# A change to a kernel

A Trainium2 kernel in Tile. Each change is traced through the code before it is run; then its result is given, and at the end why.

## The inputs

From the reference program:

~~~python
kernel_name = 'mk_decoder_preln_d2_seqx_r4_004f61'
~~~

The reference program's inputs, by name, type and shape:

~~~text
x: float32 [32, 100, 256]
ctx_768: float32 [32, 361, 192]
mask_BxS2_bk0: bool [32, 361]
mask_1x1xSxS2_bk0: bool [1, 1, 100, 361]
L0_attn_w_qkv: float32 [256, 768]
L0_attn_w_proj: float32 [256, 256]
L0_xattn_ln_x_g: float32 [192]
L0_xattn_ln_x_b: float32 [192]
L0_xattn_ln_l_g: float32 [256]
L0_xattn_ln_l_b: float32 [256]
L0_xattn_qn_g: float32 [64]
L0_xattn_kn_g: float32 [64]
L0_xattn_Wq: float32 [256, 256]
L0_xattn_Wkv: float32 [512, 192]
L0_xattn_Wlkv: float32 [512, 256]
L0_xattn_Wo: float32 [256, 256]
L0_xattn_bo: float32 [256]
L0_ffn_in_proj_w: float32 [768, 256]
L0_ffn_in_proj_b: float32 [768]
L0_ffn_out_proj_w: float32 [256, 256]
L0_ffn_out_proj_b: float32 [256]
L0_ffn_gate_w: float32 [8, 256]
L0_ffn_gate_b: float32 [8]
L0_ffn_expert_w: float32 [8, 256, 256]
L0_ffn_expert_b: float32 [8, 256]
L0_ffn_ln1_w: float32 [256]
L0_ffn_ln1_b: float32 [256]
L0_ffn_ln2_w: float32 [256]
L0_ffn_ln2_b: float32 [256]
L1_attn_wq: float32 [256, 256]
L1_attn_bq: float32 [256]
L1_attn_wk: float32 [256, 256]
L1_attn_bk: float32 [256]
L1_attn_wv: float32 [256, 256]
L1_attn_bv: float32 [256]
L1_attn_wo: float32 [256, 256]
L1_attn_bo: float32 [256]
L1_attn_w1: float32 [16, 256]
L1_attn_b1: float32 [256]
L1_attn_w2: float32 [256, 16]
L1_attn_b2: float32 [16]
L1_attn_hadamard: float32 [8, 8]
L1_attn_rot: float32 [16, 8, 3]
L1_xattn_ln_gamma: float32 [256]
L1_xattn_ln_beta: float32 [256]
L1_xattn_Wq: float32 [256, 1024]
L1_xattn_Wkv: float32 [192, 2048]
L1_xattn_Wo: float32 [1024, 256]
L1_xattn_bo: float32 [256]
L1_ffn_shared_w1: float32 [1024, 256]
L1_ffn_shared_w2: float32 [256, 1024]
L1_ffn_experts_w1: float32 [8, 1024, 256]
L1_ffn_experts_w2: float32 [8, 256, 1024]
L1_ffn_gate_w: float32 [8, 256]
~~~

## The kernel

This version passes the check below. Parts that the changes do not touch are left out, as marked.

~~~python
from contextlib import ExitStack
import numpy as np
import concourse.bass as bass
import concourse.tile as tile
from concourse import mybir
from concourse.masks import make_identity
from concourse._compat import with_exitstack
F32 = mybir.dt.float32
U8 = mybir.dt.uint8
U32 = mybir.dt.uint32
I32 = mybir.dt.int32
AF = mybir.ActivationFunctionType
ALU = mybir.AluOpType
AX = mybir.AxisListType
P = 128
B, T, D = 32, 100, 256
S2, DC = 361, 192
G = 4
NG = B // G
GT = G * T
H = 16
XH = 4
E = 8
HID = 1024
NTOK = B * T
NCH = NTOK // 128
TILES = (2 * NTOK + E * 127) // 128
ROW = D + E + 1
BIG = 3.0e38
EPS = 1e-5
CCH = [(0, 128), (128, 128), (256, 105)]
# ... lines 32 to 41 left out
def places(names):
    at, out = 0, {}
# ... lines 44 to 48 left out
COL_AT, N_COLS = places(COLS)
@with_exitstack
def kernel_body(ctx: ExitStack, tc: tile.TileContext, io: dict, out: bass.AP):
    nc = tc.nc
    const = ctx.enter_context(tc.tile_pool(name="const", bufs=1))
    small = ctx.enter_context(tc.tile_pool(name="small", bufs=3))
# ... lines 55 to 58 left out
    def sc_tile():
        return psc.tile([P, 2, 512], F32, tag="sc", name="sc")
    def mm_tile():
        return pmm.tile([P, 512], F32, tag="mm", name="mm")
    def po_tile():
        return ppo.tile([P, 512], F32, tag="po", name="po")
    ident = const.tile([P, P], F32, name="ident")
    make_identity(nc, ident)
    neghalf = const.tile([P, G], F32, name="neghalf")
    nc.gpsimd.memset(neghalf, -0.5)
    half = const.tile([P, 8], F32, name="half")
    nc.gpsimd.memset(half, 0.5)
# ... lines 71 to 75 left out
    def row(name, n=T):
        a, b = ROW_AT[name]
        return rows[:n, a:b]
    def col(name, i=0, n=P):
        a, _ = COL_AT[name]
        return cols[:n, a + i : a + i + 1]
    def bc(ap, axis, n):
        ap = ap.unsqueeze(axis)
        shape = list(ap.shape)
        shape[axis] = n
        return ap.to_broadcast(shape)
    turn = [0]
    def evac(dst, src):
        turn[0] += 1
        if turn[0] % 2:
            nc.vector.tensor_copy(dst, src)
        else:
            nc.scalar.copy(dst, src)
    def evac_affine(dst, src, scale=None, bias=None):
        turn[0] += 1
        if turn[0] % 2 == 0:
            nc.scalar.activation(
                dst, src, AF.Identity, bias=0.0 if bias is None else bias,
                scale=1.0 if scale is None else scale,
            )
        elif scale is None:
            nc.vector.tensor_scalar(dst, src, bias, None, ALU.add)
        elif bias is None:
# ... lines 104 to 110 stand in the diff
        rs = small.tile([P, G], F32, tag="rs", name="rs")
# ... lines 112 to 118 stand in the diff
                dst[:, i, :], src[:, i, :], mv[:np_, i, 0:1], rs[:np_, i : i + 1],
                ALU.subtract, ALU.mult,
            )
    def transposed(dst, src, gain=None, bias=None, tiles=None):
        if tiles is None:
            ps = sc_tile()
            ps = [ps[:, 0, :], ps[:, 1, :]]
        else:
            ps = [tiles() for _ in range(2)]
        for c in range(2):
            for i in range(G):
                nc.tensor.transpose(
                    ps[c][:, i * T : (i + 1) * T], src[:, i, c * P : (c + 1) * P], ident[:T, :T]
                )
        for c in range(2):
            if gain is None:
                evac(dst[:, c, :], ps[c][:, :GT])
            else:
                evac_affine(dst[:, c, :], ps[c][:, :GT], col(gain, c), col(bias, c))
    def project(ps, lhsT, rhs):
        n = len(lhsT)
        for k in range(n):
            nc.tensor.matmul(ps, lhsT[k], rhs[k], start=(k == 0), stop=(k == n - 1))
    xpool_cm = tc.tile_pool(name="xp", bufs=1)
    xpool = xpool_cm.__enter__()
    xs = [xpool.tile([T, G, D], F32, tag=f"x{g}", name=f"x{g}") for g in range(NG)]
    def load_x(g):
        nc.sync.dma_start(xs[g], io["x"][g * G : (g + 1) * G].rearrange("b t d -> t b d"))
    wt_open = {}
    def open_weights(n, bufs=1):
# ... lines 149 to 152 left out
    def close_weights(n):
        wt_open.pop(n).__exit__(None, None, None)
    def weight(pool, name, k, n, p=P):
        t = pool.tile([p, k // p, n], F32, tag=name, name=name)
        nc.sync.dma_start(t, io[name].rearrange("(c p) n -> p c n", p=p))
        return t
    def plain(pool, name, shape):
        t = pool.tile(shape, F32, tag=name, name=name)
        nc.sync.dma_start(t, io[name])
# ... lines 162 to 171 left out
    def heads_attention(pool, w, wo, bias, norm, turn, res, fill):
        qTs, kTs, vas, exs, eTs, backs, oTs, turned_ = {}, {}, {}, {}, {}, {}, {}, {}
        def queries_or_keys(g, m):
            if m == 0:
                qTs[g] = pool.tile([P, 2, 2, GT], F32, tag="qT", name="qT")
                kTs[g] = pool.tile([P, 2, GT], F32, tag="kT", name="kT")
# ... lines 178 to 183 left out
            if m < 2:
                for e, keep in enumerate((col("even"), col("odd"))):
                    dst = qTs[g][:, e, c, :]
                    if e == 0:
                        nc.scalar.activation(
                            dst, ps[:, :GT], AF.Identity, scale=keep,
                            bias=0.0 if bias is None else qbias[:, c : c + 1],
# ... lines 191 to 209 left out
        def values(s):
            g, i = s // G, s % G
            va = pool.tile([T, H * 17 + 15], F32, tag="va17", name="va17", bufs=3)
# ... lines 213 to 228 left out
        def scores(s):
            g, i = s // G, s % G
            tok = slice(i * T, (i + 1) * T)
            both = [sc_tile() for _ in range(2)]
            for j in range(4):
                for r in range(4):
                    p0, c, e = 32 * r, j // 2, j % 2
                    nc.tensor.matmul(
                        both[r // 2][:T, r % 2, j * T : (j + 1) * T],
                        qTs[g][p0 : p0 + 32, e, c, tok], kTs[g][p0 : p0 + 32, c, tok],
                        start=True, stop=True,
                    )
            return both
# ... lines 242 to 248 left out
            nmx = small.tile([T, 8], F32, tag="nmx", name="nmx")
            nc.vector.tensor_reduce(nmx, sm, AX.X, ALU.max, negate=True)
            nc.gpsimd.tensor_tensor(sm, sm, bc(nmx, 2, T), ALU.add)
            ex = pool.tile([T, 8, T], F32, tag="ex", name="ex", bufs=4)
            nc.scalar.activation(ex, sm, AF.Exp, scale=0.25)
            exs[s, hf] = ex
        def turn_weights(s):
            for r in range(4):
                pt = mm_tile()
                for j in range(4):
                    nc.tensor.transpose(
                        pt[:T, j * T : (j + 1) * T], exs[s, r // 2][:, 4 * (r % 2) + j, :],
                        ident[:T, :T],
                    )
                eT = pool.tile([T, 4, T], F32, tag="eT", name="eT", bufs=6)
                dst = eT.rearrange("p j q -> p (j q)")
                if r == 2:
                    nc.vector.tensor_copy(dst, pt[:T, :GT])
                else:
                    nc.scalar.copy(dst, pt[:T, :GT])
                eTs[s, r] = eT
            exs.pop((s, 0)), exs.pop((s, 1))
        def sums(s):
            po = po_tile()
            for r in range(4):
                for j in range(4):
                    h0 = (8 * (j // 2) + 2 * r + j % 2) * 17
                    nc.tensor.matmul(
                        po[32 * j : 32 * j + 32, r * T : (r + 1) * T], vas[s][:, h0 : h0 + 32],
                        eTs[s, r][:, j, :], start=True, stop=True, tile_position=(0, 32 * j),
                    )
            back = pool.tile([P, GT], F32, tag="back", name="back")
            nc.scalar.copy(back, po[:, :GT])
            backs[s] = back
            vas.pop(s)
        def divided(s):
            pt = mm_tile()
# ... lines 286 to 289 left out
            p3 = pt[:T, :].rearrange("p (h d) -> p h d", d=32)
            rc = small.tile([T, H], F32, tag="rc", name="rc")
# ... lines 292 to 295 left out
        def turn_sums(s):
            pt = mm_tile()
# ... lines 298 to 303 left out
            oT = pool.tile([P, 2, T], F32, tag="oT", name="oT")
# ... lines 305 to 307 left out
        def output(s):
            oT = oTs.pop(s)
            ps = mm_tile()
            project(ps[:T, :D], [oT[:, k, :] for k in range(2)], [wo[:, k, :] for k in range(2)])
            res(s, ps[:T, :D])
        with tc.manual_schedule(engines={mybir.EngineType.PE}):
            normed = {0: norm(0)}
            turned_[0] = turn(0, normed.pop(0))
# ... lines 316 to 318 left out
            ps = scores(0)
            for hf in range(2):
                soften(0, hf, ps[hf])
            normed[1] = norm(1)
            for s in range(B + 1 + fill.steps):
                g, i = s // G + 1, s % G
                more = s + 1 < B
                if more:
                    ps = scores(s + 1)
                    soften(s + 1, 0, ps[0])
                if g < NG:
                    if i == 0:
                        turned_[g] = turn(g, normed.pop(g))
                    for m in ((0,), (1,), (2, 3), ())[i]:
                        queries_or_keys(g, m)
                if i == 2 and g + 1 < NG:
                    normed[g + 1] = norm(g + 1)
                fill(s, 0)
                if 1 <= s <= B:
# ... lines 338 to 340 left out
                if s < B:
                    turn_weights(s)
                fill(s, 1)
                if more:
                    values(s + 1)
                if 1 <= s <= B:
                    turn_sums(s - 1)
                if s < B:
                    sums(s)
                fill(s, 2)
                if 1 <= s <= B:
# ... lines 352 to 360 stand in the diff
            xn = pool.tile([T, G, D], F32, tag="xn", name="xn")
            layernorm(xn, xs[g], G)
            return xn
        def turn_group(g, xn):
            xT = pool.tile([P, 2, GT], F32, tag="xT", name="xT", bufs=3)
            transposed(xT, xn, tiles=mm_tile)
            return xT, xT
        def res(s, ps):
            xi = xs[s // G][:, s % G, :]
# ... lines 370 to 373 left out
        heads_attention(pool, a0_w, a0_wo, None, norm, turn_group, res, fill)
    close_weights(0)
    w2 = open_weights(2)
    f0_w = weight(w2, "f0_w", D, 768)
    f0_wo = weight(w2, "f0_wo", D, D)
    f0_wg = weight(w2, "f0_wg", D, E)
    f0_we = weight(w2, "f0_we", D, E * D)
    f0_eb = plain(w2, "f0_eb", [E, D])
    rope = plain(w2, "rope", [T, 2, D])
# ... lines 383 to 457 stand in the diff
            nc.vector.tensor_reduce(
                ss, sq.rearrange("p k (h d) -> p (k h) d", d=64), AX.X, ALU.add
            )
            rt = small.tile([P, 5 * XH], F32, tag="rt", name="rt")
            nc.gpsimd.tensor_tensor(
                rt, ss, half[:, 0:1].to_broadcast([P, 5 * XH]), ALU.pow
            )
            rn = small.tile([P, 5 * XH], F32, tag="rn", name="rn")
            nc.vector.tensor_scalar(rn, rt, 0.125, 1e-8, ALU.mult, ALU.max)
            nc.vector.reciprocal(rn, rn)
            kn_ = pool.tile([P, 5, D], F32, tag="kn", name="kn")
            nc.gpsimd.tensor_tensor(
# ... lines 470 to 546 stand in the diff
                [x0_wo[:, c, :] for c in range(2)],
            )
# ... lines 549 to 564 stand in the diff
        idf = small.tile([P, G, 2], F32, tag="idf", name="idf")
        hot = small.tile([P, 2, G, 8], F32, tag="hot", name="hot")
        for i in range(n):
            nc.vector.max(top[:np_, i, :], val[:, i, :])
            nc.vector.max_index(idx[:np_, i, :], top[:np_, i, :], val[:, i, :])
        nc.vector.tensor_copy(idf[:np_, :n, :], idx[:np_, :n, 0:2])
        for k in range(2):
            nc.vector.tensor_tensor(
                hot[:np_, k, :n, :], bc(iota8[:np_], 1, n),
                idf[:np_, :n, k : k + 1].to_broadcast([np_, n, 8]), ALU.is_equal,
# ... lines 575 to 578 left out
    a1_w = weight(w3, "a1_w", D, 768)
    a1_wo = weight(w3, "a1_wo", D, D)
    a1_w1 = w3.tile([P, 2, D], F32, name="a1_w1")
    nc.gpsimd.memset(a1_w1, 0.0)
    for r in range(4):
        for e in range(2):
            p0 = 32 * r + 16 * e
            nc.sync.dma_start(a1_w1[p0 : p0 + 16, e, :], io["a1_w1"])
# ... lines 587 to 594 left out
    with tc.tile_pool(name="f0", bufs=2) as pool:
        xls = {}
        def norm(g):
            xl = pool.tile([T, G, D], F32, tag="xl", name="xl", bufs=4)
            layernorm(xl, xs[g], G)
            xr = pool.tile([T, G, D], F32, tag="xr", name="xr", bufs=1)
            xw = pool.tile([T, G, D], F32, tag="xw", name="xw", bufs=1)
            nc.gpsimd.tensor_tensor(xr, xl, bc(rope[:, 0, :], 1, G), ALU.mult)
# ... lines 603 to 630 left out
        def gating(g):
# ... lines 632 to 645 left out
            nmx = small.tile([T, G], F32, tag="nmg", name="nmg")
# ... lines 647 to 649 left out
            sm = small.tile([T, G], F32, tag="smg", name="smg")
# ... lines 651 to 654 left out
            _, hot = top2(pool, gt, G, row("iota", P))
# ... lines 656 to 726 left out
        half = slice(64 * e, 64 * e + 64)
# ... lines 728 to 733 left out
    with tc.tile_pool(name="a1", bufs=2) as pool, tc.tile_pool(name="a1p", bufs=1) as fixed:
# ... lines 735 to 756 left out
        ps = mm_tile()
# ... lines 758 to 761 left out
            xn = pool.tile([T, G, D], F32, tag="xn", name="xn", bufs=1)
# ... lines 763 to 846 left out
        def head_sums(sq):
            ps = mm_tile()
            for q in range(4):
                for i in range(G):
                    nc.tensor.matmul(
                        ps[32 * i : 32 * i + 32, :T], a1_sum[:, q, :],
                        sq[:, q, i * T : (i + 1) * T], start=(q == 0), stop=(q == 3),
                        tile_position=(0, 32 * i),
                    )
            return ps
        def attend(g, qq, pk, mo):
# ... lines 858 to 869 left out
            one = pool.tile([P, T], F32, tag="one", name="one")
# ... lines 871 to 873 left out
            for i0 in range(0, G, 2):
                ps = sc_tile()
                for i in range(2):
                    p0 = 32 * (i0 + i)
# ... lines 878 to 890 left out
        for n, (g, m, r2) in enumerate(steps):
# ... lines 892 to 896 left out
            po = second(h1s)
# ... lines 898 to 907 left out
            if n % 8 == 7:
                pk = head_sums(sq)
                kk = pool.tile([P, T], F32, tag="kk", name="kk")
                evac(kk, pk[:, :T])
                ended = (g, qq, kk, groups.pop(g)[1])
# ... lines 913 to 915 left out
    def load_expert(e):
        w1 = w5.tile([P, 2, HID], F32, tag="w1", name="w1")
        nc.scalar.dma_start(w1, io["f1_w1"][e].rearrange("(c p) n -> p c n", p=P))
        w2 = w5.tile([P, 8, D], F32, tag="w2", name="w2")
        nc.scalar.dma_start(w2, io["f1_w2"][e].rearrange("(c p) n -> p c n", p=P))
        return w1, w2
# ... lines 922 to 925 left out
    with tc.tile_pool(name="x1", bufs=2) as pool, tc.tile_pool(name="x1p", bufs=1) as fixed:
        m8 = fixed.tile([T, S2], U8, name="m8")
        nc.sync.dma_start(m8, io["m1"])
        def context(b):
            cT = pool.tile([P, 2, S2], F32, tag="cT", name="cT", bufs=3)
            nc.sync.dma_start(cT[:, 0, :], io["ctxT"][b, 0:P])
            for e in range(2):
                nc.sync.dma_start(cT[64 * e : 64 * e + 64, 1, :], io["ctxT"][b, P:DC])
            return cT
        cTs = {b: context(b) for b in range(2)}
        empty = fixed.tile([P, ROW], F32, name="empty")
# ... lines 937 to 942 left out
            nc.sync.dma_start(sorted_dram[t * P : (t + 1) * P, :], empty)
        mb = fixed.tile([T, S2], F32, name="mb1")
        nc.gpsimd.tensor_scalar(mb, m8, -BIG, BIG, ALU.mult, ALU.add)
        m32 = fixed.tile([T, S2], F32, name="m32")
        nc.gpsimd.tensor_copy(m32, m8)
        some = fixed.tile([T, 2], F32, name="some")
        nc.vector.tensor_reduce(some[:, 0:1], m32, AX.X, ALU.max)
        nc.vector.reciprocal(some[:, 1:2], some[:, 0:1])
        valid = fixed.tile([T, 1], F32, name="valid")
# ... lines 952 to 959 stand in the diff
            transposed(lnT, ln, "x1_g", "x1_b")
            return lnT
        def queries(qT, lnT, m):
            ps = mm_tile()
            project(
                ps[:, :GT], [x1_wq[:, k, m * P : (m + 1) * P] for k in range(2)],
                [lnT[:, k, :] for k in range(2)],
            )
            nc.scalar.mul(qT[:, m, :], ps[:, :GT], -0.125)
        def query_tile():
            return pool.tile([P, 8, GT], F32, tag="qT", name="qT")
        def keys(u):
            b, q4 = u // 4, u % 4
            cT = cTs[b]
            kT = pool.tile([P, 2, S2], F32, tag="kT", name="kT", bufs=3)
            ps = [mm_tile() for _ in range(2)]
            for c in range(2):
                m = 2 * q4 + c
                nc.tensor.matmul(
                    ps[c][:, :S2], x1_wa[:, m * P : (m + 1) * P], cT[:, 0, :],
                    start=True, stop=False,
                )
            for c in range(2):
                half = slice(64 * c, 64 * c + 64)
                nc.tensor.matmul(
                    ps[c][:, :S2], x1_wbk[half, q4, :], cT[half, 1, :], start=False, stop=True
                )
            nc.scalar.copy(kT[:, 0, :], ps[0][:, :S2])
            nc.vector.tensor_copy(kT[:, 1, :], ps[1][:, :S2])
            return kT
        def values(vb, u, last):
            b, v0 = u // 4, 512 * (u % 4 // 2)
            cT = cTs[b]
            ps = [mm_tile() for _ in range(2)]
            if last:
                k0, kn = CCH[2]
                parts = [(slice(k0, k0 + kn), kn, v0 + 256 * e, 256) for e in range(2)]
            else:
                parts = [(slice(k0, k0 + kn), kn, v0, 512) for k0, kn in CCH[:2]]
            for e, (at, kn, c0, n) in enumerate(parts):
                nc.tensor.matmul(
                    ps[e][:kn, :n], cT[:, 0, at], x1_wa[:, 1024 + c0 : 1024 + c0 + n],
                    start=True, stop=False,
                )
            for e, (at, kn, c0, n) in enumerate(parts):
                half = slice(64 * e, 64 * e + 64)
# ... lines 1006 to 1009 left out
            for e, (at, kn, c0, n) in enumerate(parts):
                src = ps[e][:kn, :n].rearrange("p (h d) -> p h d", d=64)
                dst = vb[:kn, 2, 4 * e : 4 * e + 4, :] if last else vb[:kn, e, :, :]
# ... lines 1013 to 1016 left out
        def scores(u, c, ex, sm):
            q4, i = u % 4, u // 4 % G
            tok = slice(i * T, (i + 1) * T)
            qT, kT = qTs[u // 16], kTs[u]
            ps = sc_tile()
            for e in range(2):
                p0, m = 64 * e, 2 * q4 + c
                nc.tensor.matmul(
                    ps[:T, e, :S2], qT[p0 : p0 + 64, m, tok], kT[p0 : p0 + 64, c, :],
                    start=True, stop=True,
                )
            s = pool.tile([T, 2, S2], F32, tag="s", name="s")
            nmx = small.tile([T, 2], F32, tag="nmx", name="nmx")
            for e in range(2):
                nc.vector.tensor_tensor_reduce(
                    s[:, e, :], ps[:T, e, :S2], mb, 1.0, 3.4e38, ALU.add, ALU.min,
                    nmx[:, e : e + 1],
                )
                nc.scalar.activation(
                    ex[:, 2 * c + e, :], s[:, e, :], AF.Exp, bias=nmx[:, e : e + 1], scale=-1.0,
                    accum_out=sm[:, 2 * c + e : 2 * c + e + 1],
                )
        def divided(ex, sm):
            rc = small.tile([T, 4], F32, tag="rc4", name="rc4")
            nc.vector.reciprocal(rc, sm)
            nc.gpsimd.tensor_tensor(ex, ex, bc(rc, 2, S2), ALU.mult)
        def turn_weights(ex):
            eT = pool.tile([P, 3, 4, T], F32, tag="eT", name="eT")
            for k, (k0, kn) in enumerate(CCH):
                pt = mm_tile()
                for j in range(4):
                    nc.tensor.transpose(
                        pt[:kn, j * T : (j + 1) * T], ex[:, j, k0 : k0 + kn], ident[:T, :T]
                    )
                dst = eT[:kn, k].rearrange("p h t -> p (h t)")
                if k == 1:
                    nc.vector.tensor_copy(dst, pt[:kn, :GT])
                else:
                    nc.scalar.copy(dst, pt[:kn, :GT])
            return eT
        def sums(u, eT, vb, oT):
            q4 = u % 4
            po = po_tile()
            for m in range(2):
                for k, (k0, kn) in enumerate(CCH):
                    for e in range(2):
                        h = 2 * m + e
                        nc.tensor.matmul(
                            po[64 * e : 64 * e + 64, m * T : (m + 1) * T],
                            vb[:kn, k, 4 * (u % 2) + h, :], eT[:kn, k, h, :],
                            start=(k == 0), stop=(k == 2), tile_position=(0, 64 * e),
                        )
            nc.vector.tensor_copy(
                oT[:, 2 * q4 : 2 * q4 + 2, :].rearrange("p m t -> p (m t)"), po[:, : 2 * T]
            )
# ... lines 1072 to 1082 left out
                pool.tile([T, 4, S2], F32, tag="ex", name="ex", bufs=3),
                small.tile([T, 4], F32, tag="sm4", name="sm4"),
            )
        def value_tile():
            return pool.tile([P, 3, 8, 64], F32, tag="vb", name="vb", bufs=3)
        NU = 4 * B
        qTs, kTs, vbs, exs, eTs, oTs = {}, {}, {}, {}, {}, {}
        with tc.manual_schedule(engines={mybir.EngineType.PE}):
# ... lines 1091 to 1134 left out
                        oTs[u // 4] = pool.tile([P, 8, T], F32, tag="oT", name="oT")
# ... lines 1136 to 1151 left out
    with tc.tile_pool(name="f1r", bufs=1) as fixed:
# ... lines 1153 to 1168 left out
        with tc.tile_pool(name="f1s", bufs=2) as pool:
            wg = pool.tile([P, 2, E], F32, name="f1_wg", bufs=1)
            nc.scalar.dma_start(wg, io["f1_wg"].rearrange("(c p) n -> p c n", p=P))
            before = pool.tile([P, 2, P], F32, name="before", bufs=1)
# ... lines 1173 to 1193 left out
                mv = small.tile([P, G, 2], F32, tag="mv", name="mv")
                va = small.tile([P, G], F32, tag="va", name="va")
# ... lines 1196 to 1355 left out
        with tc.tile_pool(name="f1t", bufs=2) as pool:
            def first(t):
# ... lines 1358 to 1367 left out
                pt = mm_tile()
# ... lines 1369 to 1385 left out
            def second(t, xg, h, e):
                ps = sc_tile()
                hT = pool.tile([P, 8, P], F32, tag="hgT", name="hgT")
                for n in range(2):
                    for m in range(4):
                        nc.tensor.transpose(
                            ps[:, n, m * P : (m + 1) * P],
                            h[:, (4 * n + m) * P : (4 * n + m + 1) * P], ident,
                        )
                    evac(hT[:, 4 * n : 4 * n + 4, :].rearrange("p m t -> p (m t)"), ps[:, n, :])
                po = po_tile()
                project(
                    po[:, :D], [hT[:, m, :] for m in range(8)],
# ... lines 1399 to 1403 left out
                nc.vector.tensor_reduce(g, ge, AX.X, ALU.add)
                y = pool.tile([P, D], F32, tag="y", name="y", bufs=3)
                nc.vector.tensor_scalar(y, po[:, :D], g, None, ALU.mult)
                nc.gpsimd.indirect_dma_start(
                    acc_dram[:, :],
                    bass.IndirectOffsetOnAxis(
                        ap=xg[:, D + E : ROW].bitcast(U32), axis=0
# ... lines 1411 to 1416 left out
                if t + 1 < TILES:
                    ready = first(t + 1)
                second(t, *now)
    for n in range(0, NTOK, 640):
        nc.sync.dma_start(out[n : n + 640, :], acc_dram[n : n + 640, :])
    wx_cm.__exit__(None, None, None)
    close_weights(5)
def _columns(v, p=P):
# ... lines 1425 to 1430 stand in the diff
    f = np.float32
    pos = np.arange(T, dtype=f)[:, None]
    inv = (f(1.0) / f(10000.0) ** (np.arange(0, 16, 2, dtype=f) / f(16))).astype(f)
    ang = pos * inv[None, :]
    cos = np.tile(np.repeat(np.cos(ang), 2, axis=1), (1, H))
    sin = np.tile(np.repeat(np.sin(ang), 2, axis=1) * np.tile([-1.0, 1.0], 8), (1, H))
    rope = np.stack([cos, sin], axis=1).astype(f)
    causal = np.where(np.tril(np.ones((T, T), bool)), 0.0, -1e30).astype(f)
    even = ((np.arange(P) // 16) % 2 == 0).astype(f)
    row = {
        "x0_bo": a["L0_xattn_bo"], "f0_bv": a["L0_ffn_in_proj_b"][512:],
        "f0_bo": a["L0_ffn_out_proj_b"], "f0_ln1w": a["L0_ffn_ln1_w"],
        "f0_ln1b": a["L0_ffn_ln1_b"], "f0_ln2w": a["L0_ffn_ln2_w"], "f0_ln2b": a["L0_ffn_ln2_b"],
        "f0_gb": a["L0_ffn_gate_b"], "a1_bo": a["L1_attn_bo"],
# ... lines 1445 to 1451 stand in the diff
        "f0_bq": _columns(a["L0_ffn_in_proj_b"][:256]),
        "f0_bk": _columns(a["L0_ffn_in_proj_b"][256:512]),
        "a1_bq": _columns(a["L1_attn_bq"]), "a1_bk": _columns(a["L1_attn_bk"]),
        "a1_bv": _columns(a["L1_attn_bv"]), "a1_b1": _columns(a["L1_attn_b1"]), "x1_g": _columns(a["L1_xattn_ln_gamma"]),
        "x1_b": _columns(a["L1_xattn_ln_beta"]), "even": _columns(even),
        "odd": _columns(f(1) - even),
    }
    had = np.zeros((16, 16), f)
    had[:8, :8] = had[8:, 8:] = a["L1_attn_hadamard"]
    had32 = np.zeros((16, 32), f)
    had32[:, :16] = had
    rot = a["L1_attn_rot"][:, :4, 0].reshape(4, 4, 4)
    rot = np.repeat(rot.transpose(1, 0, 2).reshape(4, 16), 32, axis=0)
    im = np.zeros((P, P), f)
    total = np.zeros((P, 4, 2 * H), f)
# ... lines 1467 to 1471 left out
    sel = np.zeros((P, 2, 2 * H), f)
    for c in range(2):
        for p in range(P):
            sel[p, c, 8 * c + p // 16] = sel[p, c, H + 8 * c + p // 16] = 1.0
    return {
        "x": a["x"], "ctx": a["ctx_768"], "ctxT": a["ctx_768"].transpose(0, 2, 1),
        "m0": a["mask_BxS2_bk0"],
        "m1": a["mask_1x1xSxS2_bk0"].reshape(T, S2),
        "rows": np.concatenate([row[n] for n, _ in ROWS])[None, :],
# ... lines 1481 to 1488 stand in the diff
        "f0_eb": a["L0_ffn_expert_b"],
        "a1_w": np.concatenate([a["L1_attn_wq"], a["L1_attn_wk"], a["L1_attn_wv"]], axis=1),
        "a1_wo": a["L1_attn_wo"], "a1_w1": a["L1_attn_w1"], "a1_w2t": a["L1_attn_w2"].T,
        "a1_b2": a["L1_attn_b2"][:, None], "a1_had": had, "a1_hadT": np.tile(had32, (1, 4)),
        "a1_rot": rot, "a1_im": im, "a1_sum": total,
        "x1_wq": a["L1_xattn_Wq"], "x1_wkv": a["L1_xattn_Wkv"], "x1_wo": a["L1_xattn_Wo"],
        "f1_w1": np.concatenate(
            [a["L1_ffn_shared_w1"][None], a["L1_ffn_experts_w1"]]
        ).transpose(0, 2, 1),
        "f1_w2": np.concatenate(
# ... lines 1499 to 1502 left out
def kernel(**inputs):
# ... lines 1504 to 1506 left out
    arrays, io = {}, {}
    for name, v in _layout({k: np.asarray(v) for k, v in inputs.items()}).items():
        v = np.ascontiguousarray(v)
        arrays[f"in_{name}"] = v
        io[name] = nc.dram_tensor(
# ... lines 1512 to 1514 left out
    with tile.TileContext(nc) as tc:
        kernel_body(tc, io, out)
    r = run_bass_kernel_spmd(nc, [arrays], core_ids=[0])
    return r.results[0]["out_x"].reshape(B, T, D)
~~~

## The check

Each version is built for the chip and then run in the instruction-level simulator with its race detector on. The run must end, and the outputs must be finite and agree with the reference within bounds. A version can fail by a data race, a semaphore race, a deadlock, NaN or inf, wrong values, a read of memory that it has not written, or a refusal by the build. The simulator fills memory that was never written with NaN and refuses most reads of bytes that still belong to an earlier tile. Tile gives a tile its slot at its first write; tiles of one tag take their slots in the order in which the code first writes them, while other ready work may be reordered; a deadlock over slots is found when the kernel is built.

## Change 1, to the kernel above

~~~diff
--- before.py
+++ after.py
@@ -104,7 +104,7 @@
             nc.vector.tensor_scalar(dst, src, scale, None, ALU.mult)
         else:
             nc.vector.tensor_scalar(dst, src, scale, bias, ALU.mult, ALU.add)
-    def layernorm(dst, src, n, np_=T):
+    def layernorm(dst, src, n, np_=T, twice=False):
         st = small.tile([P, G, 6], F32, tag="st", name="st")
         mv = small.tile([P, G, 2], F32, tag="mv", name="mv")
         va = small.tile([P, G], F32, tag="va", name="va")
@@ -112,7 +112,12 @@
         for i in range(n):
             nc.vector.bn_stats(st[:np_, i, :], src[:, i, :])
             nc.vector.bn_aggr(mv[:np_, i, :], st[:np_, i, :])
-        nc.vector.tensor_scalar_add(va[:np_, :n], mv[:np_, :n, 1], EPS)
+        if twice:
+            nc.vector.tensor_scalar(
+                va[:np_, :n], mv[:np_, :n, 1], 1.0 + EPS, EPS * EPS, ALU.mult, ALU.add
+            )
+        else:
+            nc.vector.tensor_scalar_add(va[:np_, :n], mv[:np_, :n, 1], EPS)
         nc.gpsimd.tensor_tensor(rs[:np_, :n], va[:np_, :n], neghalf[:np_, :n], ALU.pow)
         for i in range(n):
             nc.vector.tensor_scalar(
@@ -352,9 +357,12 @@
                     output(s - 1)
                 fill(s, 3)
     w1 = open_weights(1)
-    x0_wq = weight(w1, "x0_wq", D, D)
-    x0_wkv = weight(w1, "x0_wkv", DC, 512, 96)
-    x0_wlkv = weight(w1, "x0_wlkv", D, 512)
+    x0_wa = w1.tile([P, 512], F32, name="x0_wa")
+    nc.sync.dma_start(x0_wa, io["x0_wkv"][0:P])
+    x0_wb = w1.tile([P, 512], F32, name="x0_wb")
+    for e in range(2):
+        nc.sync.dma_start(x0_wb[64 * e : 64 * e + 64], io["x0_wkv"][P:DC])
+    x0_wl = weight(w1, "x0_wl", D, 768)
     x0_wo = weight(w1, "x0_wo", D, D)
     with tc.tile_pool(name="a0", bufs=2) as pool:
         def norm(g):
@@ -383,75 +391,116 @@
     kch = CCH + [(S2, T)]
     NK = S2 + T
     with tc.tile_pool(name="x0", bufs=2) as pool, tc.tile_pool(name="x0p", bufs=1) as fixed:
-        cbuf, kbuf, vbuf = [], [], []
+        cbuf, kbuf, mbuf = [], [], []
         for n in range(3):
-            vb = fixed.tile([P, 4, XH, 65], F32, tag=f"vb{n}", name=f"vb{n}")
-            nc.gpsimd.memset(vb[:, :, :, 64:65], 1.0)
-            vbuf.append(vb)
-        for n in range(2):
             cb = fixed.tile([P, 3, DC], F32, tag=f"cb{n}", name=f"cb{n}")
             nc.gpsimd.memset(cb[96:128, 2, :], 0.0)
             kb = fixed.tile([P, 5, D], F32, tag=f"kb{n}", name=f"kb{n}")
             nc.gpsimd.memset(kb[96:128, 2:5, :], 0.0)
+            mb = fixed.tile([T, NK], F32, tag=f"mb{n}", name=f"mb{n}")
+            nc.gpsimd.memset(mb[:, S2:], 0.0)
             cbuf.append(cb)
             kbuf.append(kb)
+            mbuf.append(mb)
+        gains = fixed.tile([P, 1], F32, name="gains")
+        nc.vector.tensor_scalar(gains, col("x0_qg"), col("x0_kg"), -0.125, ALU.mult, ALU.mult)
         def latents(g):
-            lat = pool.tile([T, G, D], F32, tag="lat", name="lat", bufs=1)
-            layernorm(lat, xs[g], G)
             ln = pool.tile([T, G, D], F32, tag="ln", name="ln", bufs=1)
-            layernorm(ln, lat, G)
+            layernorm(ln, xs[g], G, twice=True)
+            return ln
+        def latents_turned(ln):
             lnT = pool.tile([P, 2, GT], F32, tag="lnT", name="lnT")
-            transposed(lnT, ln, "x0_lg", "x0_lb")
+            transposed(lnT, ln, "x0_lg", "x0_lb", tiles=mm_tile)
             return lnT
-        def keys(b, lnT):
+        cbs, cns, cTs, kbs, kns, vbs, kTs, exs, eTs, oTs = {}, {}, {}, {}, {}, {}, {}, {}, {}, {}
+        def context(b):
+            cb = cbuf[b % 3]
+            nc.sync.dma_start(
+                cb[:, 0:2, :], io["ctx"][b, 0:256].rearrange("(c p) d -> p c d", p=P)
+            )
+            nc.sync.dma_start(cb[:105, 2, :], io["ctx"][b, 256:S2])
+            cbs[b] = cb
+        def context_normed(b):
+            cn = pool.tile([P, 3, DC], F32, tag="cn", name="cn")
+            layernorm(cn, cbs.pop(b), 3, P)
+            cns[b] = cn
+        def context_turned(b):
+            cn = cns.pop(b)
+            cT = pool.tile([P, 2, S2], F32, tag="cT", name="cT")
+            for c in range(2):
+                pt = mm_tile()
+                for k, (k0, kn) in enumerate(CCH):
+                    if c == 0:
+                        nc.tensor.transpose(
+                            pt[:, k0 : k0 + kn], cn[:kn, k, 0:P], ident[:kn, :kn]
+                        )
+                        continue
+                    for e in range(2):
+                        nc.tensor.matmul(
+                            pt[64 * e : 64 * e + 64, k0 : k0 + kn], cn[:kn, k, P:DC],
+                            ident[:kn, :kn], start=True, stop=True, tile_position=(0, 64 * e),
+                        )
+                nc.scalar.activation(
+                    cT[:, c, :], pt[:, :S2], AF.Identity, bias=col("x0_xb", c),
+                    scale=col("x0_xg", c),
+                )
+            cTs[b] = cT
+        def keys_values(b):
+            cT = cTs[b]
+            kb = kbs[b] = kbuf[b % 3]
+            vb = vbs[b] = pool.tile([P, 4, D], F32, tag="vb", name="vb", bufs=4)
+            ps = [mm_tile() for _ in range(2)]
+            at = [slice(k0, k0 + kn) for k0, kn in CCH[:2]]
+            for n in range(2):
+                for j in range(2):
+                    k = (n + j) % 2
+                    nc.tensor.matmul(
+                        ps[j][:, k * D : (k + 1) * D], cT[:, 0, at[k]],
+                        x0_wa[:, j * D : (j + 1) * D], start=True, stop=False,
+                    )
+                for j in range(2):
+                    k = (n + j) % 2
+                    half = slice(64 * k, 64 * k + 64)
+                    nc.tensor.matmul(
+                        ps[j][:, k * D : (k + 1) * D], cT[half, 1, at[k]],
+                        x0_wb[half, j * D : (j + 1) * D], start=False, stop=True,
+                    )
+            nc.scalar.copy(kb[:, 0:2, :].rearrange("p k d -> p (k d)"), ps[0])
+            nc.vector.tensor_copy(vb[:, 0:2, :].rearrange("p k d -> p (k d)"), ps[1])
+        def keys_values_last(b):
+            cT, kb, vb = cTs.pop(b), kbs[b], vbs[b]
+            k0, kn = CCH[2]
+            at = slice(k0, k0 + kn)
+            ps = [mm_tile() for _ in range(2)]
+            for j in range(2):
+                nc.tensor.matmul(
+                    ps[j][:kn, :D], cT[:, 0, at], x0_wa[:, j * D : (j + 1) * D],
+                    start=True, stop=False,
+                )
+            for j in range(2):
+                half = slice(64 * j, 64 * j + 64)
+                nc.tensor.matmul(
+                    ps[j][:kn, :D], cT[half, 1, at], x0_wb[half, j * D : (j + 1) * D],
+                    start=False, stop=True,
+                )
+            nc.scalar.copy(kb[:kn, 2, :], ps[0][:kn, :D])
+            nc.vector.tensor_copy(vb[:kn, 2, :], ps[1][:kn, :D])
+        def own_keys_values(b):
+            kb, vb, lnT = kbs.pop(b), vbs[b], lnTs[b // G]
             i = b % G
             tok = slice(i * T, (i + 1) * T)
-            cb, kb, vb = cbuf[b % 2], kbuf[b % 2], vbuf[b % 3]
-            nc.sync.dma_start(
-                cb[:, 0:2, :], io["ctx"][b, 0:256].rearrange("(c p) d -> p c d", p=P)
-            )
-            nc.sync.dma_start(cb[:105, 2, :], io["ctx"][b, 256:S2])
-            m8 = pool.tile([T, S2], U8, tag="m8", name="m8")
-            nc.sync.dma_start(m8, io["m0"][b : b + 1].to_broadcast([T, S2]))
-            mb = pool.tile([T, NK], F32, tag="mb", name="mb")
-            nc.gpsimd.memset(mb[:, S2:], 0.0)
-            nc.gpsimd.tensor_scalar(mb[:, :S2], m8, BIG, -BIG, ALU.mult, ALU.add)
-            cn = pool.tile([P, 3, DC], F32, tag="cn", name="cn")
-            layernorm(cn, cb, 3, P)
-            pt = sc_tile()
-            for c in range(2):
-                for k, (k0, kn) in enumerate(CCH):
-                    nc.tensor.transpose(
-                        pt[:96, c, k0 : k0 + kn], cn[:kn, k, c * 96 : (c + 1) * 96],
-                        ident[:kn, :kn],
-                    )
-            cT = pool.tile([96, 2, S2], F32, tag="cT", name="cT")
-            for c in range(2):
-                evac_affine(
-                    cT[:, c, :], pt[:96, c, :S2], col("x0_xg", c, 96), col("x0_xb", c, 96)
-                )
-            for k, (k0, kn) in enumerate(kch):
-                ps = mm_tile()
-                if k < 3:
-                    project(
-                        ps[:kn, :], [cT[:, c, k0 : k0 + kn] for c in range(2)],
-                        [x0_wkv[:, c, :] for c in range(2)],
-                    )
-                else:
-                    project(
-                        ps[:kn, :], [lnT[:, c, tok] for c in range(2)],
-                        [x0_wlkv[:, c, :] for c in range(2)],
-                    )
-                nc.scalar.copy(kb[:kn, k, :], ps[:kn, 0:D])
-                nc.vector.tensor_copy(
-                    vb[:kn, k, :, 0:64], ps[:kn, D:512].rearrange("p (h d) -> p h d", d=64)
-                )
+            ps = mm_tile()
+            project(
+                ps[:T, :], [lnT[:, c, tok] for c in range(2)],
+                [x0_wl[:, c, 0:512] for c in range(2)],
+            )
+            nc.scalar.copy(kb[:T, 3:5, :].rearrange("p k d -> p (k d)"), ps[:T, :])
             ps = mm_tile()
             project(
                 ps[:T, :D], [lnT[:, c, tok] for c in range(2)],
-                [x0_wq[:, c, :] for c in range(2)],
-            )
-            nc.scalar.copy(kb[:T, 4, :], ps[:T, :D])
+                [x0_wl[:, c, 512:768] for c in range(2)],
+            )
+            nc.vector.tensor_copy(vb[:T, 3, :], ps[:T, :D])
             sq = pool.tile([P, 5, D], F32, tag="sq", name="sq", bufs=1)
             nc.scalar.activation(sq, kb, AF.Square)
             ss = small.tile([P, 5 * XH], F32, tag="ss", name="ss")
@@ -470,77 +519,101 @@
                 kn_.rearrange("p k (h d) -> p (k h) d", d=64),
                 kb.rearrange("p k (h d) -> p (k h) d", d=64), bc(rn, 2, 64), ALU.mult,
             )
-            return kn_, vb, mb
-        def weights(kn_, vb, mb):
-            kT = pool.tile([P, 2, NK], F32, tag="kT", name="kT")
-            for c in range(2):
-                pt = mm_tile()
-                for k, (k0, kn) in enumerate(kch):
-                    nc.tensor.transpose(
-                        pt[:, k0 : k0 + kn], kn_[:kn, k, c * P : (c + 1) * P],
-                        ident[:kn, :kn],
-                    )
-                evac_affine(kT[:, c, :], pt[:, :NK], scale=col("x0_kg"))
-            qT = pool.tile([P, 2, T], F32, tag="qT", name="qT")
+            kns[b] = kn_
+        def keys_turned(b, c):
+            if c == 0:
+                kTs[b] = [
+                    pool.tile([P, 2, NK], F32, tag="kT", name="kT"),
+                    pool.tile([P, 2, T], F32, tag="qT", name="qT"),
+                ]
+            kT, qT = kTs[b]
+            kn_ = kns[b]
+            pt = mm_tile()
+            for k, (k0, kn) in enumerate(kch):
+                nc.tensor.transpose(
+                    pt[:, k0 : k0 + kn], kn_[:kn, k, c * P : (c + 1) * P], ident[:kn, :kn]
+                )
+            if c == 0:
+                nc.scalar.copy(kT[:, c, :], pt[:, :NK])
+                return
+            nc.vector.tensor_copy(kT[:, c, :], pt[:, :NK])
             pt = mm_tile()
             for c in range(2):
                 nc.tensor.transpose(
-                    pt[:, c * T : (c + 1) * T], kn_[:T, 4, c * P : (c + 1) * P],
-                    ident[:T, :T],
+                    pt[:, c * T : (c + 1) * T], kn_[:T, 4, c * P : (c + 1) * P], ident[:T, :T]
                 )
             nc.vector.tensor_scalar(
-                qT.rearrange("p c t -> p (c t)"), pt[:, : 2 * T], col("x0_qg"), 0.125,
-                ALU.mult, ALU.mult,
-            )
-            ex = pool.tile([T, XH, NK], F32, tag="ex", name="ex")
+                qT.rearrange("p c t -> p (c t)"), pt[:, : 2 * T], gains, None, ALU.mult
+            )
+            kns.pop(b)
+        def mask(b):
+            m8 = pool.tile([T, S2], U8, tag="m8", name="m8")
+            nc.sync.dma_start(m8, io["m0"][b : b + 1].to_broadcast([T, S2]))
+            nc.gpsimd.tensor_scalar(mbuf[b % 3][:, :S2], m8, -BIG, BIG, ALU.mult, ALU.add)
+        def scores(b, c):
+            if c == 0:
+                exs[b] = (
+                    pool.tile([T, XH, NK], F32, tag="ex", name="ex"),
+                    small.tile([T, XH], F32, tag="sm4", name="sm4"),
+                )
+            ex, sm = exs[b]
+            kT, qT = kTs[b]
+            ps = sc_tile()
+            for e in range(2):
+                p0 = 64 * e
+                nc.tensor.matmul(
+                    ps[:T, e, :NK], qT[p0 : p0 + 64, c, :], kT[p0 : p0 + 64, c, :],
+                    start=True, stop=True,
+                )
+            s = pool.tile([T, 2, NK], F32, tag="s", name="s")
+            nmx = small.tile([T, 2], F32, tag="nmx", name="nmx")
+            for e in range(2):
+                nc.vector.tensor_tensor_reduce(
+                    s[:, e, :], ps[:T, e, :NK], mbuf[b % 3], 1.0, 3.4e38, ALU.add, ALU.min,
+                    nmx[:, e : e + 1],
+                )
+                nc.scalar.activation(
+                    ex[:, 2 * c + e, :], s[:, e, :], AF.Exp, bias=nmx[:, e : e + 1], scale=-1.0,
+                    accum_out=sm[:, 2 * c + e : 2 * c + e + 1],
+                )
+            if c == 1:
+                kTs.pop(b)
+                rc = small.tile([T, XH], F32, tag="rc4", name="rc4")
+                nc.vector.reciprocal(rc, sm)
+                nc.gpsimd.tensor_tensor(ex, ex, bc(rc, 2, NK), ALU.mult)
+        def turn_weights(b, k):
+            ex = exs[b][0]
+            if k == 0:
+                eTs[b] = pool.tile([P, 4, XH, T], F32, tag="eT", name="eT", bufs=1)
+            k0, kn = kch[k]
+            pt = mm_tile()
+            for h in range(XH):
+                nc.tensor.transpose(
+                    pt[:kn, h * T : (h + 1) * T], ex[:, h, k0 : k0 + kn], ident[:T, :T]
+                )
+            dst = eTs[b][:kn, k].rearrange("p h t -> p (h t)")
+            if k == 1:
+                nc.vector.tensor_copy(dst, pt[:kn, : XH * T])
+            else:
+                nc.scalar.copy(dst, pt[:kn, : XH * T])
+        def sums(b):
+            eT, vb = eTs.pop(b), vbs.pop(b)
+            exs.pop(b)
+            po = po_tile()
             for c in range(2):
-                ps = sc_tile()
-                for e in range(2):
-                    p0 = 64 * e
-                    nc.tensor.matmul(
-                        ps[:T, e, :NK], qT[p0 : p0 + 64, c, :], kT[p0 : p0 + 64, c, :],
-                        start=True, stop=True,
-                    )
-                s = pool.tile([T, 2, NK], F32, tag="s", name="s")
-                nc.vector.tensor_tensor(s, ps[:T, :, :NK], bc(mb, 1, 2), ALU.add)
-                nmx = small.tile([T, 2], F32, tag="nmx", name="nmx")
-                nc.vector.tensor_reduce(nmx, s, AX.X, ALU.max, negate=True)
-                for e in range(2):
-                    nc.scalar.activation(
-                        ex[:, 2 * c + e, :], s[:, e, :], AF.Exp, bias=nmx[:, e : e + 1]
-                    )
-            return ex, vb
-        def sums(b, ex, vb):
-            eT = pool.tile([P, 4, XH, T], F32, tag="eT", name="eT")
-            for k, (k0, kn) in enumerate(kch):
-                pt = mm_tile()
-                for h in range(XH):
-                    nc.tensor.transpose(
-                        pt[:kn, h * T : (h + 1) * T], ex[:, h, k0 : k0 + kn],
-                        ident[:T, :T],
-                    )
-                evac(eT[:kn, k].rearrange("p h t -> p (h t)"), pt[:kn, : XH * T])
-            po = po_tile()
-            for h in range(XH):
                 for k, (k0, kn) in enumerate(kch):
-                    nc.tensor.matmul(
-                        po[:T, h * 65 : (h + 1) * 65], eT[:kn, k, h, :], vb[:kn, k, h, :],
-                        start=(k == 0), stop=(k == 3),
-                    )
-            p3 = po[:T, : XH * 65].rearrange("p (h d) -> p h d", d=65)
-            rc = small.tile([T, XH], F32, tag="rc4", name="rc4")
-            nc.vector.reciprocal(rc, p3[:, :, 64])
-            o = pool.tile([T, XH, 64], F32, tag="o", name="o")
-            nc.vector.tensor_tensor(o, p3[:, :, 0:64], bc(rc, 2, 64), ALU.mult)
-            pt = mm_tile()
-            for c in range(2):
-                nc.tensor.transpose(
-                    pt[:, c * T : (c + 1) * T],
-                    o[:, 2 * c : 2 * c + 2, :].rearrange("p h d -> p (h d)"),
-                    ident[:T, :T],
-                )
+                    for e in range(2):
+                        h = 2 * c + e
+                        nc.tensor.matmul(
+                            po[64 * e : 64 * e + 64, c * T : (c + 1) * T],
+                            vb[:kn, k, h * 64 : (h + 1) * 64], eT[:kn, k, h, :],
+                            start=(k == 0), stop=(k == 3), tile_position=(0, 64 * e),
+                        )
             oT = pool.tile([P, 2, T], F32, tag="oT", name="oT")
-            evac(oT.rearrange("p c t -> p (c t)"), pt[:, : 2 * T])
+            nc.scalar.copy(oT.rearrange("p c t -> p (c t)"), po[:, : 2 * T])
+            oTs[b] = oT
+        def output(b):
+            oT = oTs.pop(b)
             ps = mm_tile()
             project(
                 ps[:T, :D], [oT[:, c, :] for c in range(2)],
@@ -549,16 +622,39 @@
             xi = xs[b // G][:, b % G, :]
             nc.vector.tensor_tensor(xi, xi, ps[:T, :D], ALU.add)
             nc.gpsimd.tensor_tensor(xi, xi, row("x0_bo"), ALU.add)
-        normed, weighed = {}, {}
-        for n in range(B + 2):
-            if n < B:
-                if n % G == 0:
-                    lnT = latents(n // G)
-                normed[n] = keys(n, lnT)
-            if 1 <= n <= B:
-                weighed[n - 1] = weights(*normed.pop(n - 1))
-            if n >= 2:
-                sums(n - 2, *weighed.pop(n - 2))
+        lns, lnTs = {}, {}
+        def at(b, f, *args):
+            if 0 <= b < B:
+                f(b, *args)
+        with tc.manual_schedule(engines={mybir.EngineType.PE}):
+            for b in range(2):
+                context(b)
+            lns[0] = latents(0)
+            context_normed(0)
+            lnTs[0] = latents_turned(lns.pop(0))
+            for n in range(-4, B + 1):
+                at(n + 6, context)
+                g = (n + 5) // G
+                if (n + 5) % G == 2 and g + 1 < NG:
+                    lns[g + 1] = latents(g + 1)
+                at(n + 2, mask)
+                at(n + 5, context_normed)
+                at(n + 1, scores, 0)
+                at(n + 3, keys_values)
+                at(n + 1, scores, 1)
+                at(n + 2, keys_turned, 0)
+                at(n + 3, keys_values_last)
+                for k in range(2):
+                    at(n, turn_weights, k)
+                at(n + 3, own_keys_values)
+                for k in range(2, 4):
+                    at(n, turn_weights, k)
+                at(n + 2, keys_turned, 1)
+                at(n - 1, output)
+                at(n + 4, context_turned)
+                if (n + 4) % G == 3 and (n + 4) // G + 1 < NG:
+                    lnTs[(n + 4) // G + 1] = latents_turned(lns.pop((n + 4) // G + 1))
+                at(n, sums)
     def top2(pool, val, n, iota8, np_=T):
         top = small.tile([P, G, 8], F32, tag="top", name="top")
         idx = small.tile([P, G, 8], U32, tag="idx", name="idx")
@@ -952,8 +1048,7 @@
         nc.vector.tensor_tensor(valid, some[:, 0:1], some[:, 1:2], ALU.mult)
         def normed(g):
             xn = pool.tile([T, G, D], F32, tag="xn", name="xn", bufs=1)
-            layernorm(xn, xs[g], G)
-            layernorm(xn, xn, G)
+            layernorm(xn, xs[g], G, twice=True)
             return xn
         def turned(ln):
             lnT = pool.tile([P, 2, GT], F32, tag="lnT", name="lnT", bufs=1)
@@ -1425,6 +1520,8 @@
     c = np.zeros((P, v.size // p), v.dtype)
     c[:p] = v.reshape(-1, p).T
     return c
+def _split(v):
+    return np.stack([v[:P], np.tile(v[P:], 2)], axis=1)
 def _by_rows(w):
     return w.reshape(2, 4, 32, -1).transpose(1, 0, 2, 3).reshape(w.shape)
 def _layout(a):
@@ -1445,7 +1542,7 @@
         "x1_bo": a["L1_xattn_bo"], "iota": np.arange(8, dtype=f),
     }
     col = {
-        "x0_xg": _columns(a["L0_xattn_ln_x_g"], 96), "x0_xb": _columns(a["L0_xattn_ln_x_b"], 96),
+        "x0_xg": _split(a["L0_xattn_ln_x_g"]), "x0_xb": _split(a["L0_xattn_ln_x_b"]),
         "x0_lg": _columns(a["L0_xattn_ln_l_g"]), "x0_lb": _columns(a["L0_xattn_ln_l_b"]),
         "x0_qg": _columns(np.tile(a["L0_xattn_qn_g"], 2)),
         "x0_kg": _columns(np.tile(a["L0_xattn_kn_g"], 2)),
@@ -1481,8 +1578,10 @@
         "cols": np.concatenate([col[n] for n, _ in COLS], axis=1),
         "causal": causal, "rope": rope, "a1_sel": sel,
         "a0_w": a["L0_attn_w_qkv"], "a0_wo": _by_rows(a["L0_attn_w_proj"]),
-        "x0_wq": a["L0_xattn_Wq"].T, "x0_wkv": a["L0_xattn_Wkv"].T,
-        "x0_wlkv": a["L0_xattn_Wlkv"].T, "x0_wo": a["L0_xattn_Wo"].T,
+        "x0_wkv": a["L0_xattn_Wkv"].T, "x0_wo": a["L0_xattn_Wo"].T,
+        "x0_wl": np.concatenate(
+            [a["L0_xattn_Wlkv"][:D], a["L0_xattn_Wq"], a["L0_xattn_Wlkv"][D:]]
+        ).T,
         "f0_w": a["L0_ffn_in_proj_w"].T, "f0_wo": _by_rows(a["L0_ffn_out_proj_w"].T),
         "f0_wg": a["L0_ffn_gate_w"].T,
         "f0_we": a["L0_ffn_expert_w"].transpose(2, 0, 1).reshape(D, E * D),
~~~

### Trace

1. Hunks in order.
- `layernorm` gains `twice`, a new formula for `va`.
- Pool `w1`: `x0_wa`, `x0_wb` [128,512] and `x0_wl` [128,2,768] replace three weights.
- Block `x0`: `cbuf`, `kbuf`, `mbuf` three deep, `gains`, tag `vb` with bufs=4, and `keys` split into stages on PSUM tag `mm`.
- `keys_turned`, `mask`, `scores` (tag `sc`), `turn_weights` (`eT`, bufs=1), `sums` (tag `po`), `output`.
- A new loop `range(-4, B + 1)` under `manual_schedule` for PE.
- x1 `normed` uses `twice=True`.
- Host: `_split`, `x0_wl`.

2. Is `twice` the double norm? After one norm the mean is 0 and the variance is v/(v+eps). The second divides by sqrt(v/(v+eps)+eps). The product of both divisors is sqrt(v + eps·v + eps²), which is `1.0 + EPS, EPS * EPS` applied to `mv[..., 1]`. The formula is exact.

3. Loop order in Python, with each stage's trip n for batch b: context b-6, normed b-5, turned b-4, keys_values and own b-3, mask and keys_turned b-2, scores b-1, turn_weights and sums b, output b+1.
- The prologue covers context 0, 1 and normed 0.
- n=-4: context(2), normed(1), turned(0). n=-3: keys_values(0) finds `cTs[0]`. n=-1: scores(0) finds `kTs[0]` from n=-2.
- n=32: output(31), the last.
- `latents(g+1)` runs at n=4g-3 and is turned at n=4g-1. `own_keys_values(4g+4)` needs it at n=4g+1. `lns[1]` is made at n=-3, `lns[7]` at n=21.
Every dictionary entry exists before its pop.

4. Fixed rings. context(b+3) is traced at n=b-3, after normed(b) read `cb` at b-5. `kb` is written and read wholly in trip b-3. `mask(b)` writes at b-2, scores read at b-1, and the next write of that buffer is at b+1. `xs[g]` is read by latents at 4g-7, before output(4g) at 4g+1. No stage sees a later batch's data.

5. Slots: does any first write need a release that stands later on PE?
- `vb`, bufs=4: written at b-3, last read by sums(b). vb(b+4) is written at b+1, after it.
- `cT`, bufs=2: written at the end of b-4, last read in b-3.
- `lnT`, bufs=2: lnT[g+1] is written at 4g-1 into the slot of lnT[g-1], last read by own(4g-1) at 4g-4.
- `ln`, bufs=1: freed at 4g-1, next written at 4g+1.
- `kn`: written b-3, last read b-2; kn(b+1) is written in between, so two are live and bufs=2 holds them.
- `kT`, `qT`: read early in b-1, two suffice.
- `ex`: written b-1, read b; ex(b+2) comes at b+1.
- `eT`, bufs=1: written and read in trip b. `oT`: written at the end of b, read in b+1.
- `mm`: two live at most. The pool's bufs are left out; x1 `keys` also holds two at once, so at least two exist.
No cycle appears.

6. Unwritten reads. `layernorm(cn, cb, 3, P)` reads all 128 partitions of chunk 2: the DMA writes `cb[:105, 2]` and the memset covers 96:128. `activation(sq, kb, Square)` reads all of `kb`: chunks 0:2 get 128 rows, chunk 2 gets 105, chunks 3:5 get 100, and `memset(kb[96:128, 2:5, :])` fills the rest. `vb` is read as `[:kn, k]`, matching writes of 128, 128, 105 and 100 rows. `pt[:, :S2]` for c=1 is written by both halves over 361 columns. `mb[:, S2:]` is set once. All reads are covered.

7. `keys_values` accumulation: do two groups collide in one bank? Each `ps[j]` is one bank with two 256-column groups.
- n=0: ps0 columns 0:256 start, ps1 columns 256:512 start, then both finish with `start=False`.
- n=1: ps0 256:512 and ps1 0:256 start and finish.
The Trainium skill (PSUM — Partial Sum Buffer) states that a first matmul clears bits over the bank and leaves data. The n=0 groups are complete before that clear, so their sums stay.

8. Row tiles. The `half` matmuls have K=64. At n=0, rows 0:64 write ps0 and rows 64:128 write ps1; at n=1 they swap. Adjacent row tiles always go to different banks. Between rows 0:64 on ps0 and rows 64:128 on ps0 stand two full-row matmuls, and the Trainium skill (TensorE: Matmul & The Clock Gate) states that matmuls start and end in program order. The ps0 full-row matmul therefore separates the two. `keys_values_last` uses one bank per half.

9. Values of K and V. `cT[:, 1, :]` holds features 128:192 in both halves, as do `x0_wb` and `_split`. `_split` yields [128,2], the width `_columns(v, 96)` gave for 192 values. The copy for c=1 is `cn.T @ ident` in column tiles (0,0) and (0,64), single matmuls on disjoint columns. j=0 takes columns 0:256 (keys) into `kb[:, 0:2]`, j=1 values into `vb`, both laid out `(k d)`. `x0_wl` columns are keys, queries, values, so 0:512 fills `kb` chunks 3 and 4 and 512:768 fills `vb[:T, 3]`. That agrees with the old placement.

10. Softmax signs. `gains` = qg·kg·(-0.125) per partition moves the key gain onto q, and PSUM holds -score. The mask m8·(-BIG)+BIG is 0 where kept and 3e38 where masked, finite in fp32. `nmx` is the minimum of s. Exp(-s + nmx) = exp(score - max), and masked entries give 0. The 100 own-key columns are never masked, so `sm` is at least 1 and `rc` is finite. `col("x0_kg")` is a [128,1] fp32 pointer scalar, legal on VectorE.

11. `sums`. For c=0 two groups open in partitions 0:64 and 64:128, which are different quadrants, so neither clears the other's bits. c=1 starts after c=0 has ended. Head h=2c+e lands at partition 64e, chunk c, feature 128c+64e, matching `x0_wo[:, c, :]`. GpSimd touches only SBUF, `ex`, `rc`, `m8` and `mbuf` among it.

12. Space per partition, in bytes.
- `fixed`: cb 6912, kb 15360, mb 5532, about 27.8 K.
- `pool`: ln 4096, lnT 6400, cn 4608, cT 5776, vb 16384, sq 5120, kn 10240, kT 7376, qT 1600, m8 about 770, ex 14752, s 7376, eT 6400, oT 1600, about 92.5 K.
- The new total is about 120.3 K. The old one was fixed 27.3 K plus pool about 92.7 K, about 120 K.
- `w1` is 12288 before and after.
Growth is well under 1 KiB. Parts of the other pools are left out, so no full total can be formed.

13. Weighing. No fault follows from the printed lines. The riskiest new access is the swapped row-tile write in `keys_values`, closed by `k = (n + j) % 2` with the full-row `start=True` matmuls between uses of a bank. Next come the slot rings under the fixed PE order, closed in step 5. The forecast is a pass.

Verdict before the run: it passes the check (chance of passing: 80 in 100).

### Result

The version failed with a data race.

~~~text
PsumBankConflict: PSUM bank conflict (core 0): PE WRITE(mm_4045) and the earlier PE WRITE(mm_4045) both use PSUM bank 5, partitions 0-31, and nothing orders them: the earlier instruction is PE instruction #2004 and engine PE is only synchronized with PE instructions through #2001. PSUM collision: two Tensor Engine matmuls from different row tiles (stationary operands at SBUF partitions 0 and 64, tiling mode 64x128) write the same PSUM bank quadrant (partitions 0-127 and 0-127) without ordering. The PE array runs different row tiles of one tiling mode concurrently; on trn2 this is NRT error 1004 (PSUM_COLLISION) at 4 or more fp32 columns per matmul and silently wrong sums at 1-2 columns.
Prior Instruction I-4049 :  PE Matmult wait:S[Activation_49]>=299 out=[dt.float32@mm_4045_set:[[512, 128], [1, 256]]] in=[dt.float32@x0_wb_121_set:[[512, 64], [1, 256]], dt.float32@cT_3993_set+361:[[722, 64], [1, 128]]] start_tensor_calc=False stop_tensor_calc=True tile_size=(64, 128) tile_position=(0, 0) 
Current Instruction I-4053 :  PE Matmult out=[dt.float32@mm_4045_set+256:[[512, 128], [1, 256]]] in=[dt.float32@x0_wb_121_set+32768:[[512, 64], [1, 256]], dt.float32@cT_3993_set+46697:[[722, 64], [1, 128]]] start_tensor_calc=False stop_tensor_calc=True tile_size=(64, 128) tile_position=(64, 0)  update:S[PE_49]+=7
~~~

## Trying a fix

Step 8 saw this pair and wrongly took it as ordered. The prior I-4049 writes `mm_4045` at column 0 from partitions 0-63 (tile_position (0, 0)): `n=0, j=0`. The current I-4053 writes the same bank at +256 from partitions 64-127 (position (64, 0)): `n=1, j=0`. Three PE matmuls lie between, two with full rows, but no semaphore wait; PE is synchronized only through #2001, while the prior is #2004. Start and end in program order do not keep writes from different row tiles apart. `k = (n + j) % 2` with `ps[j]` causes it, and `ps[1]` repeats it with the halves swapped. A repair can give each bank one half. Indexing the bank by `k` does that, as x1 `values` does. `keys_values_last` and `scores` already keep one half per bank.

~~~diff
--- before.py
+++ after.py
@@ -452,20 +452,16 @@
             ps = [mm_tile() for _ in range(2)]
             at = [slice(k0, k0 + kn) for k0, kn in CCH[:2]]
-            for n in range(2):
-                for j in range(2):
-                    k = (n + j) % 2
-                    nc.tensor.matmul(
-                        ps[j][:, k * D : (k + 1) * D], cT[:, 0, at[k]],
-                        x0_wa[:, j * D : (j + 1) * D], start=True, stop=False,
-                    )
-                for j in range(2):
-                    k = (n + j) % 2
-                    half = slice(64 * k, 64 * k + 64)
-                    nc.tensor.matmul(
-                        ps[j][:, k * D : (k + 1) * D], cT[half, 1, at[k]],
-                        x0_wb[half, j * D : (j + 1) * D], start=False, stop=True,
-                    )
-            nc.scalar.copy(kb[:, 0:2, :].rearrange("p k d -> p (k d)"), ps[0])
-            nc.vector.tensor_copy(vb[:, 0:2, :].rearrange("p k d -> p (k d)"), ps[1])
+            for k in range(2):
+                nc.tensor.matmul(
+                    ps[k][:, :], cT[:, 0, at[k]], x0_wa[:, :], start=True, stop=False
+                )
+            for k in range(2):
+                half = slice(64 * k, 64 * k + 64)
+                nc.tensor.matmul(
+                    ps[k][:, :], cT[half, 1, at[k]], x0_wb[half, :], start=False, stop=True
+                )
+            for k in range(2):
+                nc.scalar.copy(kb[:, k, :], ps[k][:, :D])
+                nc.vector.tensor_copy(vb[:, k, :], ps[k][:, D:])
         def keys_values_last(b):
             cT, kb, vb = cTs.pop(b), kbs[b], vbs[b]
~~~

Bank `ps[0]` now takes partial-row writes only from partitions 0-63 and `ps[1]` only from 64-127, so the reported pair is gone. Each 512-column group fills exactly one bank; keys leave from columns 0:256 and values from 256:512. Two `mm` tiles stay live and no space is added. Both banks are now read by ScalarE and VectorE, which Tile serializes. The main risk is a later fault in the new block that the stop at this matmul hid. Chance of passing: 88 in 100.

The patched version passed the check.

The patched version passed the whole check, though it was not run on a chip. That confirms that the reported pair is gone and that no second fault that the check can find is left. The half-row matmul of x1 `values`, which the try names as its model, stands in left-out lines 1006 to 1009; x1 `keys` shows the same pairing of `ps[c]` with one half in print. The patch cures the fault, because each bank now receives one half. It keeps the stages and tiles of the change. It gives up the single copy per bank: four copies replace two, and ScalarE and VectorE now take turns on each bank.

## Why change 1 failed

The message and the Trainium skill (PSUM — Partial Sum Buffer) give the rule: different row tiles of one tiling mode must not write one bank quadrant at the same time, and software must order them. Disjoint columns do not help.

Before the change, the old `keys` called `project` with operands of 96 or 128 rows from partition 0, so no bank there met two 64-row tiles.

On a chip, a real overlap at 256 columns would give error 1004. That this pair would overlap is unsettled.

The trace in hindsight. Step 8 found the exact pair and closed it wrongly: "The ps0 full-row matmul therefore separates the two." It took program order of starts and ends to mean no overlap. The TensorE page that it cites also shows row-tiled matmuls starting about 4 ns apart and running together while keeping that order, so order alone is not a wait.

No evacuation or other cross-engine dependency lies between the two writes, since both copies out of `ps` follow the loop. "Adjacent row tiles always go to different banks" is true, but the check looks for a bank quadrant that receives two row tiles of one tiling mode without a wait or an explicit drain, adjacent or not.

Step 13 named this access as the riskiest and repeated the false closure. Steps 7 and 11 hold: completed sums survive a later clear, and column tiles in different quadrants are independent. One number in step 12 is off: the old pool comes to about 92.3 K, not 92.7 K, which still leaves the growth under 1 KiB.

To carry over. When matmuls with K of 64 or less take operands from different start partitions (0 and 64, or 0, 32, 64 and 96), list for each PSUM bank every row tile that writes it during the life of its tile. Two row tiles of one tiling mode in one bank quadrant need a real wait or an explicit drain between them, or separate banks; PE program order and matmuls in between do not satisfy the check.
